# A change to a kernel

A Trainium2 kernel in raw Bass. Each change is traced through the code before it is run; then its result is given, and at the end why.

## The inputs

From the reference program:

~~~python
kernel_name = 'mk_macaron_d1_jaxref_r8_615368'
_drawn_inputs = setup_inputs
def setup_inputs(seed: int=0):
    np.random.seed(seed)
    _w = jnp.asarray
    def _L0_attn_setup():
        import jax, jax.numpy as jnp
        import numpy as np
        EPS = 1e-05
        NUM_HEADS = 16
        FEATURE_DIM = 16
        CHUNK = 64
        def _phi(x):
            f = x.shape[-1]
            return (x[..., :, None] * x[..., None, :]).reshape(*x.shape[:-1], f * f)
        key = jax.random.key(seed)
        ks = jax.random.split(key, 5)
        b, l, d = (4, 256, 128)
        h, f = (NUM_HEADS, FEATURE_DIM)
        hd = d // h
        scale = 0.02
        return {'hidden_states': jax.random.normal(ks[0], (b, l, d), jnp.float32), 'Wq': jax.random.normal(ks[1], (d, h * f), jnp.float32) * scale, 'Wk': jax.random.normal(ks[2], (d, h * f), jnp.float32) * scale, 'Wv': jax.random.normal(ks[3], (d, h * hd), jnp.float32) * scale, 'Wo': jax.random.normal(ks[4], (h * hd, d), jnp.float32) * scale}
    _L0_attn_in = _L0_attn_setup()
    def _L0_ffn_setup():
        import jax, jax.numpy as jnp
        import numpy as np
        K = 2
        CAP_FACTOR = 1.25
        key = jax.random.key(seed)
        ks = jax.random.split(key, 6)
        B, T, C, H, E = (8, 256, 128, 512, 8)
        return {'x': jax.random.normal(ks[0], (B, T, C), dtype=jnp.float32), 'Wr': jax.random.normal(ks[1], (C, E), dtype=jnp.float32) * 0.02, 'W1': jax.random.normal(ks[2], (E, C, H), dtype=jnp.float32) * 0.02, 'b1': jax.random.normal(ks[3], (E, H), dtype=jnp.float32) * 0.02, 'W2': jax.random.normal(ks[4], (E, H, C), dtype=jnp.float32) * 0.02, 'b2': jax.random.normal(ks[5], (E, C), dtype=jnp.float32) * 0.02}
    _L0_ffn_in = _L0_ffn_setup()
    _d = {'L0_attn_hidden_states': _L0_attn_in['hidden_states'], 'L0_attn_Wq': _L0_attn_in['Wq'], 'L0_attn_Wk': _L0_attn_in['Wk'], 'L0_attn_Wv': _L0_attn_in['Wv'], 'L0_attn_Wo': _L0_attn_in['Wo'], 'L0_ffn_Wr': _L0_ffn_in['Wr'], 'L0_ffn_W1': _L0_ffn_in['W1'], 'L0_ffn_b1': _L0_ffn_in['b1'], 'L0_ffn_W2': _L0_ffn_in['W2'], 'L0_ffn_b2': _L0_ffn_in['b2']}
    _x0 = _d['L0_attn_hidden_states']
    _d['L0_attn_hidden_states'] = jax.random.normal(jax.random.fold_in(jax.random.key(seed), 1), (8, 256, 128), dtype=_x0.dtype)
    del _x0
    return _d
def setup_inputs(seed=0):
    import zlib
    import numpy as np
    out = dict(_drawn_inputs(seed))
    spreads = {}
    factors = {'L0_attn_Wq': 6.404,
     'L0_attn_Wk': 6.228,
     'L0_attn_Wv': 4.762,
     'L0_attn_Wo': 4.704,
     'L0_ffn_Wr': 4.659,
     'L0_ffn_W1': 5.232,
     'L0_ffn_b1': 8.0,
     'L0_ffn_W2': 4.298,
     'L0_ffn_b2': 8.0}
    for name, (base, spread) in spreads.items():
        noise = np.random.default_rng([zlib.crc32(name.encode()), seed]).standard_normal(out[name].shape)
        drawn = base * np.exp(spread * noise) if base else spread * noise
        out[name] = jnp.asarray(drawn.astype(out[name].dtype))
    for name, factor in factors.items():
        out[name] = (out[name] * factor).astype(out[name].dtype)
    return out
~~~

## The kernel

This version passes the check below. Parts that the changes do not touch are left out, as marked.

~~~python
import concourse.bass as bass
from concourse import mybir
from contextlib import ExitStack
P = 128
B, T, C = 8, 256, 128
E, HID, K_TOP = 8, 512, 2
CAP = int(T / E * 1.25)
HEADS, F, HD = 16, 16, C // 16
TT = T // P
NT = B * TT
GB = 4
NG = B // GB
GT = GB * TT
SLOTS = E * CAP
KT = 3
SP_ = KT * P
GS = GB * CAP
HC = HID // P
NP = B // 2
PT = 2 * T
PTT = 2 * TT
LN_RING = 4
VW = 32
W1_RING = 7
WARM_UP = 24
LN_EPS = 1e-5
DEN_EPS = 1e-5
BIG = 1e30
HEAD_ORDER = [0, 2, 4, 6, 1, 3, 5, 7, 8, 10, 12, 14, 9, 11, 13, 15]
HALF = HEADS // 2
ROWS = 4 * F
LOADS = 6
A_RING = 6
ON_SCALAR = {("dph", 0, 0), ("dph", 0, 1), ("dph", 1, 0), ("dph", 1, 1), ("dpl", 0, 0), ("dpl", 1, 0),
             ("ot", 1, 0), ("v", 1), ("v", 2), ("v", 3), ("v", 6), ("v", 7),
             ("xe", 0), ("xe", 1), ("xe", 3), ("xe", 4), ("xe", 5)}
SPLIT_BEHIND = {("nm", 0, 1): 1, ("c2", 0, 0): 2, ("ps", 0, 0): 1, ("up", 0, 0, 0): 1, ("up", 0, 0, 1): 1,
                ("up", 0, 0, 2): 1, ("up", 0, 0, 3): 1}
MISC = ("wc", "rx", "rl", "bt", "xt", "lg", "ps", "ot", "pw", "dph", "dpl", "yt", "cb", "qk", "v", "ox", "oT", "wo")
def weave(main, *sides):
    behind = [[] for _ in main]
    for start, every, stages in sides:
        for j, stage in enumerate(stages):
            behind[min(int(start + j * every), len(main) - 1)].append(stage)
    out = []
    for entry, extra in zip(main, behind):
        out += entry + extra
    return out
def stage_order():
    def norm(which, pair):
        return [("ln1", which, pair), ("lnx", which, pair), ("ln2", which, pair)]
    def choose(l, g):
        return [("lg", l, g, 1), ("c1", l, g), ("c2", l, g), ("ps", l, g)]
    def spread(l, g):
        return [("sm", l, g), ("pw", l, g)] + [("ot", l, g, i) for i in range(GB)]
    def dispatch(l, g):
        return [(kind, l, g, i) for i in range(GB) for kind in ("dph", "dpl")]
    def combine(l, g):
        cb = [("cb", l, g, i) for i in range(GB)]
        if (l, g) == (1, NG - 1):
            return [("yt", l, g, 1), ("yt", l, g, 2), ("yl", l, g, 1), ("yt", l, g, 3), ("ca", l, g),
                    ("yl", l, g, 2), ("yl", l, g, 3)] + cb
        return [("yt", l, g, 1), ("yt", l, g, 2), ("yl", l, g, 1), ("yl", l, g, 2)] + cb
    def weigh(l, g):
        return [("yt", l, g, 0), ("yl", l, g, 0)]
    def heads(p):
        return [("qk", p, w, c) for w in range(2) for c in range(2)]
    def experts(l, g):
        main = [[("up", l, g, 0)]]
        for e in range(E):
            if e + 1 < E:
                main.append([("up", l, g, e + 1)])
            main.append([("down", l, g, e)])
        return main
    order = [("wc",), ("rx", 0), ("ln1", 0, 0), ("rx", 1), ("ln1", 0, 1), ("warm", 6, 0), ("rl", 0), ("nm", 0, 0),
             ("rl", 1), ("nm", 0, 1), ("warm", 30, 1), ("bt",)]
    c, d = choose(0, 0), dispatch(0, 0)
    order += c[1:3] + [("warm", 10, 2), c[3], ("warm", 8, 3)] + weave([[x] for x in d], (4, 1, norm(0, 2)))
    order += weave(experts(0, 0), (.5, .5, norm(0, 3)), (0, 1, [("xt", 0, 2), ("lg", 0, 1, 0)]), (3.5, 1, [("xt", 0, 3)]),
                   (4.5, 1, choose(0, 1)), (4.5, 2, [("ex", 0, 0), ("ex", 0, 1), ("sq", 0)]),
                   (11, 1, spread(0, 0)[:1]), (8, 1, dispatch(0, 1)), (12, 1, spread(0, 0)[1:4]),
                   (22, 0, [("yt", 0, 0, 0), ("ot", 0, 0, 2), ("yl", 0, 0, 0), ("ot", 0, 0, 3)]))
# ... lines 83 to 112 left out
    order += weave(experts(1, 1), (0, 1.5, combine(1, 0)), (3.5, 1, spread(1, 1)), (13, 1.5, weigh(1, 1)))
    order += combine(1, 1)
    return order
def macaron_program(nc, x_in, wq_in, wk_in, wv_in, wo_in, wr_in, w1_in, b1_in, w2_in, b2_in, out):
    f32, f16, i32 = mybir.dt.float32, mybir.dt.float16, mybir.dt.int32
    ALU, ACT, AX = mybir.AluOpType, mybir.ActivationFunctionType, mybir.AxisListType
    ORDER = stage_order()
    nth, seen, count_of = {}, {}, {}
    item = {}
    for s in ORDER:
        nth[s] = seen.get(s[0], 0)
        count_of[s] = dict(seen)
        seen[s[0]] = nth[s] + 1
        if s[0] in MISC:
            item[s] = len(item)
    def before(stage, kind):
        return count_of[stage].get(kind, 0)
    ctx = ExitStack()
    with ctx:
        def sb(name, shape, dt=f32):
            return ctx.enter_context(nc.sbuf_tensor(name, shape, dt))
        def sem(name):
            return ctx.enter_context(nc.semaphore(name))
# ... lines 136 to 149 left out
        lg = sb("lg", [P, GT, E])
# ... lines 151 to 165 left out
        xe = sb("xe", [P, 2, 2, E, GS], f16)
        hid = sb("hid", [P, 2, HC, GS])
# ... lines 168 to 171 left out
        w1 = sb("w1", [P, 2, E, HID], f16)
        w2 = sb("w2", [P, E, HC, C])
        biasT = sb("biasT", [P, E * HC + E])
        wsm = sb("wsm", [P, 2, 8 + 3 * 256 - 128], f16)
        wo = sb("wo", [P, C])
        qk16 = sb("qk16", [P, 2, 2, 2, 2, T], f16)
        stack = sb("stack", [P, 2, 2, HALF, T], f16)
        amat = sb("amat", [P, A_RING, 2, T + P])
        wsml = amat[:, 0, :, :].rearrange("p h c -> p (h c)")[:, 0:648]
        w1s = amat[:, 1:6, :, :].rearrange("p s h c -> p (s h c)")[:, 0:W1_RING * HID].rearrange("p (s c) -> p s c", c=HID)
        vst = sb("vst", [P, 4, TT, HEADS // 2, 2 * VW])
        xy = sb("xy", [P, 2, 2, T])
# ... lines 184 to 186 left out
        oT = sb("oT", [P, T])
        eps = sb("eps", [P, 1])
        warm = sb("warm", [P, 1])
# ... lines 190 to 195 left out
        iota_i = cand[:, :, :].rearrange("p t e -> p (t e)")[:, 0:CAP].bitcast(i32)
        rank_i = rest[:, 0, :].bitcast(i32)
        psS = ctx.enter_context(nc.psum_tensor("psS", [P, 4, 512], f32))
        psY = ctx.enter_context(nc.psum_tensor("psY", [P, 2, 512], f32))
        psM = ctx.enter_context(nc.psum_tensor("psM", [P, 2, 512], f32))
        scr = nc.dram_tensor("qk_parts", [NP, 2, 2, 2, 2, P, T], f16, kind="Internal").ap()
        x_loaded = [sem(f"x_loaded{c}") for c in range(4)]
        wr_loaded, wqkv_loaded = sem("wr_loaded"), sem("wqkv_loaded")
        bias_loaded = sem("bias_loaded")
        w1_loaded = [sem(f"w1_loaded{c}") for c in range(E)]
# ... lines 206 to 208 left out
        zeros_made = sem("zeros_made")
        wsm_hi, wsm_split = sem("wsm_hi"), sem("wsm_split")
        w1_hi, w1_split = sem("w1_hi"), sem("w1_split")
        bank_ready = [sem(f"bank_ready{c}") for c in range(2)]
        bank_taken = [sem(f"bank_taken{c}") for c in range(2)]
        var_ready, std_ready, x_split = sem("var_ready"), sem("std_ready"), sem("x_split")
        mean_made = sem("mean_made")
        nm_ready, first_hi, first_split = sem("nm_ready"), sem("first_hi"), sem("first_split")
# ... lines 217 to 219 left out
        h_ready, h_taken = sem("h_ready"), sem("h_taken")
        y_ready, y_taken = sem("y_ready"), sem("y_taken")
        yh_ready, yl_ready = sem("yh_ready"), sem("yl_ready")
        qk_hi = sem("qk_hi")
        qk_stored = [sem(f"qk_stored{c}") for c in range(4)]
        stack_loaded = [sem(f"stack_loaded{c}") for c in range(2)]
        s_ready, s_taken, a_ready = sem("s_ready"), sem("s_taken"), sem("a_ready")
        av_done, xy_taken = sem("av_done"), sem("xy_taken")
        dve_step, pool_step, act_step = sem("dve_step"), sem("pool_step"), sem("act_step")
        stored = sem("stored")
        units = [(l, g) for l in range(2) for g in range(NG)]
        def wait_ready(eng, stage):
            k = item[stage]
            eng.wait_ge(bank_ready[k % 2], k // 2 + 1)
        def wait_taken(eng, stage):
            k = item[stage]
            eng.wait_ge(bank_taken[k % 2], k // 2 + 1)
        def by_scalar(stage):
            return (stage[:2] if stage[0] in ("v", "xe") else stage[:3]) in ON_SCALAR
        def move(eng, dst, src):
            if eng is nc.scalar:
                return eng.activation(dst, src, ACT.Copy)
            return eng.tensor_copy(dst, src)
        def move_out(eng, s):
# ... lines 244 to 268 left out
            elif kind == "xe":
                _, b, half = s
                if b >= 2:
                    wait_ready(eng, ("ox", b - 2))
                eng.wait_ge(av_done, 4 * b + 2 * half + 2)
                move(eng, xy[:, b % 2, half, :], psY[:, half, 0:T]).then_inc(xy_taken, 1)
        def last_unit(stage):
            return stage[0] == "cb" and stage[1:3] == units[-1]
        def weighted(stage):
            _, l, g, k = stage
            if (l, g) == units[-1] and k >= KT - 1:
                half = k - (KT - 1)
                return KT - 1, slice(half * GB // 2, (half + 1) * GB // 2)
            return k, slice(0, GB)
        def weighted_in(stage):
            k, rows = weighted(stage)
            w = (rows.stop - rows.start) * P
            return (yp[:, nth[stage] % 2, 0:w].rearrange("p (b c) -> p b c", c=C),
                    y16[:, 0, rows, k * P:(k + 1) * P], y16[:, 1, rows, k * P:(k + 1) * P])
        def bank(stage):
            return psS[:, stage[3], :] if last_unit(stage) else psM[:, item[stage] % 2, :]
        def bank16(stage):
            return bank(stage).bitcast(f16)
        def taken(stage):
            return bank_taken[item[stage] % 2]
        def token_parts(which, p):
            if which == 1:
                return xa[:, :, :, :], xTa[:, :, :, :]
            q = slice(PTT * (p % 2), PTT * (p % 2 + 1))
            return xf[:, p // 2, :, q, :], xTf[:, :, q, :]
        def parity(l, g):
            return (l * NG + g) % 2
        WR, WQ, WV = slice(0, 8), (8, 264), 520
        def by_half(row, w, j):
            return row[:, WQ[w] + j * P:WQ[w] + (j + 1) * P].rearrange("p (f a c) -> p f a c", f=F, c=2)
        def from_heads(w, j):
            return wsml[:, WQ[w]:WQ[w] + 256].rearrange("p (a j c f) -> p j f a c", j=2, c=2, f=F)[:, j]
        def in_half(pair):
            return 4 * (pair // 4) + 2 * (pair % 2) + (pair % 4) // 2
        block = ctx.enter_context(nc.Block())
        @block.sync
        def _(sp):
            def load_x(c):
                sp.dma_start(x[:, 4 * c:4 * c + 4, :],
                             x_in[2 * c:2 * c + 2].rearrange("b (t p) c -> p (b t) c", p=P)).then_inc(x_loaded[c], 16)
            load_x(0)
            load_x(1)
            sp.dma_start(bias_rows[0:E * HC], b1_in.rearrange("e (h c) -> (e h) c", c=P)).then_inc(bias_loaded, 16)
            sp.dma_start(bias_rows[E * HC:], b2_in).then_inc(bias_loaded, 16)
            for e in range(E):
                if e >= W1_RING:
                    sp.wait_ge(w1_split, e - W1_RING + 1)
                sp.dma_start(w1s[:, e % W1_RING, :], w1_in[e]).then_inc(w1_loaded[e], 16)
                sp.dma_start(w2[:, e, :, :], w2_in[e].rearrange("(h p) c -> p h c", p=P)).then_inc(w2_loaded[e], 16)
                if e in (1, 2):
                    load_x(e + 1)
                elif e == 4:
                    sp.dma_start(wsml[:, 8:264], wq_in).then_inc(wqkv_loaded, 16)
                    sp.dma_start(wsml[:, 264:520], wk_in).then_inc(wqkv_loaded, 16)
                    sp.dma_start(wsml[:, 520:648], wv_in).then_inc(wqkv_loaded, 16)
                    sp.dma_start(wo[:, :], wo_in).then_inc(wo_loaded, 16)
            n_stored = 0
            for s in ORDER:
                if s[0] == "qk":
                    _, p, w, c = s
                    wait_taken(sp, s)
                    sp.dma_start(scr[p, w, c].rearrange("b a r t -> r (b a) t"),
                                 qk16[:, w, c, :, :, :]).then_inc(qk_stored[2 * w + c], 16)
                elif s[0] == "ld":
                    b = s[1]
                    p = b // 2
                    for c in range(4):
                        sp.wait_ge(qk_stored[c], 16 * (p + 1))
                    if b >= 2:
                        sp.wait_ge(s_ready, (b - 1) * HEADS // 2)
                    for j in range(2):
                        row = ROWS * j
                        q, k = scr[p, 0, j, b % 2], scr[p, 1, j, b % 2]
                        q = q.rearrange("a (f h) t -> (a f) (h t)", f=F).unsqueeze(1).broadcast_to([2 * F, 2, HALF * T])
                        k = k.rearrange("a (f h) t -> f a (h t)", f=F)
                        sp.dma_start(stack[row:row + ROWS, b % 2, 0, :, :], q).then_inc(stack_loaded[b % 2], 16)
                        for part in range(2):
                            r = row + 2 * F * part
                            sp.dma_start(stack[r:r + 2 * F, b % 2, 1, :, :], k).then_inc(stack_loaded[b % 2], 16)
                elif s[0] == "cb" and s[1] == 1:
                    _, _, g, i = s
                    wait_taken(sp, s)
                    b = g * GB + i
                    sp.dma_start(out[b].rearrange("(t p) c -> p t c", p=P),
                                 x[:, TT * b:TT * b + TT, :]).then_inc(stored, 16)
                    n_stored += 1
            sp.wait_ge(stored, 16 * n_stored)
        @block.gpsimd
        def _(pool):
            steps = [0]
            def link(ins):
                steps[0] += 1
                ins.then_inc(pool_step, 1)
                pool.wait_ge(pool_step, steps[0])
            pool.memset(eps[:, :], LN_EPS).then_inc(eps_made, 1)
            pool.memset(ident16[:, :], 0.0)
            pool.memset(ones16[:, :], 1.0).then_inc(ones_made, 1)
            pool.iota(iota_i, pattern=[[1, CAP]], base=1, channel_multiplier=0)
            pool.iota(rank_i, pattern=[[-1, E]], base=E, channel_multiplier=0)
            link(pool.memset(ident[:, :], 0.0))
            pool.memset(mean[:, :], 1.0 / P).then_inc(mean_made, 1)
            pool.affine_select(out=ident16[:, :], in_=ident16[:, :], pattern=[[-1, P]], compare_op=ALU.not_equal,
                               fill=1.0, base=0, channel_multiplier=1)
            pool.affine_select(out=ident[:, :], in_=ident[:, :], pattern=[[-1, P]], compare_op=ALU.not_equal,
                               fill=1.0, base=0, channel_multiplier=1)
            pool.affine_select(out=upper16[:, :], in_=ones16[:, :], pattern=[[1, P]], compare_op=ALU.is_gt,
                               fill=0.0, base=0, channel_multiplier=-1)
            pool.tensor_copy(iota[:, :], iota_i)
            pool.tensor_copy(rank[:, :], rank_i).then_inc(consts_made, 1)
            pool.memset(oh[:, :, :, SLOTS:], 0.0)
            pm = pmask[:, :].rearrange("p (b k a e) -> p b k a e", b=GB, k=KT, a=2)
            link(pool.memset(pmask[:, :], 1.0))
            link(pool.affine_select(out=pm, in_=pm, pattern=[[0, GB], [P, KT], [0, 2], [-CAP, E]],
                                    compare_op=ALU.is_ge, fill=0.0, base=0, channel_multiplier=1))
            last = pool.affine_select(out=pm, in_=pm, pattern=[[0, GB], [-P, KT], [0, 2], [CAP, E]],
                                      compare_op=ALU.is_gt, fill=0.0, base=CAP, channel_multiplier=-1)
            last.then_inc(consts_made, 1)
            pool.memset(yT[:, :, :, SLOTS:], 0.0).then_inc(zeros_made, 1)
            link(pool.memset(vst[:, :, :, :, :], 0.0))
            pool.memset(vst[:, :, :, :, 2 * HD:2 * HD + 1], 1.0)
            pool.memset(vst[:, :, :, :, VW + 2 * HD + 1:VW + 2 * HD + 2], 1.0).then_inc(zeros_made, 1)
            for p in range(2):
                pool.wait_ge(first_hi, p + 1)
                parts = token_parts(0, p)[0]
                pool.tensor_tensor(parts[:, 1], xn[:, p], parts[:, 0], ALU.subtract).then_inc(first_split, 1)
            pool.wait_ge(wsm_hi, 1)
            pool.tensor_tensor(wsm[:, 1, WR], wsml[:, WR], wsm[:, 0, WR], ALU.subtract).then_inc(wsm_split, 1)
            for e in range(E):
                if e == 2:
                    pool.wait_ge(oh_ready, GB)
                pool.wait_ge(w1_hi, e + 1)
                pool.tensor_tensor(w1[:, 1, e, :], w1s[:, e % W1_RING, :], w1[:, 0, e, :], ALU.subtract).then_inc(w1_split, 1)
            pool.wait_ge(wsm_hi, 2)
            for w in range(2):
                for j in range(2):
                    pool.tensor_tensor(by_half(wsm[:, 1, :], w, j), from_heads(w, j), by_half(wsm[:, 0, :], w, j), ALU.subtract)
            pool.tensor_tensor(wsm[:, 1, WV:], wsml[:, WV:], wsm[:, 0, WV:], ALU.subtract).then_inc(wsm_split, 1)
            for s in ORDER:
                if s[0] == "sc":
                    n = nth[s]
                    pool.wait_ge(s_taken, n + 1)
                    d = amat[:, n % A_RING, :, 0:2 * P].rearrange("p h (c t) -> p h c t", t=P)
                    pool.affine_select(out=d, in_=d, pattern=[[0, 2], [0, 2], [1, P]], compare_op=ALU.is_ge,
                                       fill=0.0, base=0, channel_multiplier=-1).then_inc(a_ready, 1)
        @block.scalar
        def _(act):
            act.dma_start(wsml[:, WR], wr_in).then_inc(wr_loaded, 16)
            act.wait_ge(eps_made, 1)
            act.activation(warm[:, :], eps[:, :], ACT.Sqrt)
            def split_w1(e):
                act.wait_ge(w1_loaded[e], 16)
                act.activation(w1[:, 0, e, :], w1s[:, e % W1_RING, :], ACT.Copy).then_inc(w1_hi, 1)
            n_w1 = 0
            for s in ORDER:
                kind = s[0]
                n = nth[s]
                if kind == "ln1":
# ... lines 431 to 459 left out
                elif kind == "up":
# ... lines 461 to 465 left out
                    for c in range(HC):
                        if c % 2 == 0:
                            act.wait_ge(h_ready, 2 * n + c // 2 + 1)
                        ins = act.activation(hid[:, n % 2, c, :], psS[:, 2 * (n % 2) + c // 2, (c % 2) * GS:(c % 2 + 1) * GS],
                                             ACT.Relu, bias=biasT[:, e * HC + c:e * HC + c + 1])
                    ins.then_inc(h_taken, 1)
                elif kind == "down":
                    _, l, g, e = s
                    if n == 0:
                        act.wait_ge(zeros_made, 1)
                    act.wait_ge(y_ready, n + 1)
                    act.activation(yT[:, parity(l, g), :, e * CAP:(e + 1) * CAP],
                                   psY[:, n % 2, 0:GS].rearrange("p (b c) -> p b c", b=GB), ACT.Identity,
                                   bias=biasT[:, E * HC + e:E * HC + e + 1]).then_inc(y_taken, 1)
                elif kind == "yt":
                    _, l, g, k = s
# ... lines 482 to 493 left out
                elif kind == "sc":
                    act.wait_ge(s_ready, n + 1)
                    if n >= A_RING:
                        act.wait_ge(av_done, (n - A_RING) // 2 + 1)
                    act.activation(amat[:, n % A_RING, :, :], psS[:, 2 * (n % 2):2 * (n % 2) + 2, 0:T + P], ACT.Square)\
                        .then_inc(s_taken, 1)
                elif kind == "oT":
                    wait_ready(act, s)
                    act.activation(oT[:, :], bank(s)[:, 0:T], ACT.Copy).then_inc(taken(s), 1)
                if s == ("bt",):
                    act.wait_ge(wr_loaded, 16)
                    act.activation(wsm[:, 0, WR], wsml[:, WR], ACT.Copy).then_inc(wsm_hi, 1)
                for _ in range(SPLIT_BEHIND.get(s, 0)):
                    split_w1(n_w1)
                    n_w1 += 1
                if s == ("up", 0, 0, 1):
                    act.wait_ge(wqkv_loaded, 48)
                    for w in range(2):
                        for j in range(2):
                            act.activation(by_half(wsm[:, 0, :], w, j), from_heads(w, j), ACT.Copy)
                    act.activation(wsm[:, 0, WV:], wsml[:, WV:], ACT.Copy).then_inc(wsm_hi, 1)
            assert n_w1 == E
        @block.vector
        def _(dve):
            steps = [0]
            def link(ins):
                steps[0] += 1
                ins.then_inc(dve_step, 1)
                dve.wait_ge(dve_step, steps[0])
            def over_experts(t):
                return t[:, :].unsqueeze(2).broadcast_to([P, GT, E])
            ranks = rank[:, :].unsqueeze(1).broadcast_to([P, GT, E])
            dve.wait_ge(consts_made, 1)
            for s in ORDER:
                kind = s[0]
                n = nth[s]
                if kind == "wc":
# ... lines 531 to 643 left out
                elif kind == "pw":
                    _, l, g = s
                    if n == 0:
                        dve.wait_ge(consts_made, 2)
                    wait_ready(dve, s)
                    pm = yp[:, 0, 0:GB * KT * 2 * E]
                    if before(s, "yt"):
                        dve.wait_ge(yl_ready, before(s, "yt"))
                    dve.tensor_tensor(pm, bank(s)[:, 0:GB * KT * 2 * E], pmask[:, :], ALU.mult).then_inc(taken(s), 1)
                    wait_taken(dve, s)
                    link(dve.tensor_reduce(pslot[:, parity(l, g), :], pm.rearrange("p (s a) -> p s a", a=2 * E), AX.X, ALU.add))
# ... lines 655 to 696 left out
        def _(pe):
            mm = pe.matmul
            def take_bank(stage):
                k = item[stage]
                if k >= 2:
                    pe.wait_ge(bank_taken[k % 2], k // 2)
            def three(dst, lhs, rhs):
                mm(dst, lhs(0), rhs(0), start=True, stop=False)
                mm(dst, lhs(0), rhs(1), start=False, stop=False)
                return mm(dst, lhs(1), rhs(0), start=False, stop=True)
# ... lines 707 to 715 left out
            def keep_warm(count):
                for _ in range(count):
                    mm(psS[:, 0, 0:P], ones16[:, :], ones16[:, :], start=True, stop=True)
            keep_warm(WARM_UP)
            pe.wait_ge(consts_made, 1)
            for s in ORDER:
                kind = s[0]
                n = nth[s]
                if kind in MISC:
                    if not last_unit(s):
                        take_bank(s)
                    m = bank(s)
                last = None
                if kind == "warm":
# ... lines 730 to 799 left out
                elif kind == "up":
# ... lines 801 to 805 left out
                            wait_taken(pe, ("dpl", l, g, i))
                    if n < E:
                        pe.wait_ge(w1_split, e + 1)
                    if n >= 2:
                        pe.wait_ge(h_taken, n - 1)
                    if before(s, "sc"):
                        pe.wait_ge(s_taken, before(s, "sc"))
                    for c in range(HC):
                        dst = psS[:, 2 * (n % 2) + c // 2, (c % 2) * GS:(c % 2 + 1) * GS]
                        ins = three(dst, lambda a: w1[:, a, e, c * P:(c + 1) * P], lambda a: xe[:, u, a, e, :])
                        if c % 2:
                            ins.then_inc(h_ready, 1)
                elif kind == "down":
                    _, l, g, e = s
                    pe.wait_ge(h_taken, n + 1)
                    if n < E:
                        pe.wait_ge(w2_loaded[e], 16)
                    if n >= 2:
                        pe.wait_ge(y_taken, n - 1)
                    if before(s, "xe"):
                        pe.wait_ge(xy_taken, before(s, "xe"))
                    for c in range(HC):
                        ins = mm(psY[:, n % 2, 0:GS], w2[:, e, c, :], hid[:, n % 2, c, :], start=(c == 0), stop=(c == HC - 1))
                    ins.then_inc(y_ready, 1)
                elif kind == "yt":
                    _, l, g, k = s
# ... lines 832 to 836 left out
                        last = pe.transpose(m[:, j * P:(j + 1) * P], yT[:, parity(l, g), i, k * P:(k + 1) * P], ident[:, :])
                elif kind == "ca":
                    pe.wait_ge(yl_ready, nth[("yl",) + s[1:3] + (1,)] + 1)
                    pe.wait_ge(h_taken, before(s, "up"))
                    u = parity(*s[1:3])
                    for i in range(GB):
                        wait_taken(pe, ("ot",) + s[1:3] + (i,))
# ... lines 844 to 866 left out
                elif kind == "sc":
                    _, b, pair = s
                    if pair == 0:
                        pe.wait_ge(stack_loaded[b % 2], LOADS * 16 * (b // 2 + 1))
                    if n >= 2:
                        pe.wait_ge(s_taken, n - 1)
                    else:
                        pe.wait_ge(h_taken, before(s, "up"))
                    h = in_half(pair)
                    for st in range(TT):
                        for j in range(2):
                            rows = slice(ROWS * j, ROWS * (j + 1))
                            d = psS[:, 2 * (n % 2) + j, :]
                            q, k = stack[rows, b % 2, 0, h, :], stack[rows, b % 2, 1, h, :]
                            if st == 0:
                                mm(d[:, P:P + T], k[:, 0:P], q, start=True, stop=True)
# ... lines 883 to 885 left out
                elif kind == "av":
                    _, b, q = s
                    half = q // 2
                    if q == 0:
                        wait_taken(pe, ("v", b))
                    pe.wait_ge(a_ready, 2 * n + 2)
                    if q % 2 == 0:
                        if b:
                            pe.wait_ge(xy_taken, 2 * (b - 1) + half + 1)
                        else:
                            pe.wait_ge(y_taken, before(s, "down"))
                    for st in range(TT):
                        for j in range(4):
                            h = HEAD_ORDER[4 * q + j]
                            col = VW * ((h % 8) // 2)
                            a = amat[:, (2 * n + j // 2) % A_RING, j % 2, :]
                            v = vst[:, b % 4, st, h // 2, VW * (h % 2):VW * (h % 2) + VW]
                            if st == 0:
                                mm(psY[col:col + VW, half, 0:T], v, a[:, P:P + T], start=(q % 2 == 0), stop=False)
                            else:
                                ins = mm(psY[col:col + VW, half, P:T], v, a[:, 0:P], start=False, stop=(q % 2 == 1))
                    ins.then_inc(av_done, 1)
                elif kind == "ox":
                    b = s[1]
                    pe.wait_ge(xy_taken, 2 * b + 2)
                    for t in range(TT):
                        for half in range(2):
                            o = (2 * t + half) * P
# ... lines 914 to 922 left out
                    for t in range(TT):
                        last = mm(m[:, t * P:(t + 1) * P], oT[:, t * P:(t + 1) * P], wo[:, :], start=True, stop=True)
                if kind in MISC:
                    last.then_inc(bank_ready[item[s] % 2], 1)
INPUTS = ["L0_attn_hidden_states", "L0_attn_Wq", "L0_attn_Wk", "L0_attn_Wv", "L0_attn_Wo",
          "L0_ffn_Wr", "L0_ffn_W1", "L0_ffn_b1", "L0_ffn_W2", "L0_ffn_b2"]
def kernel(**inputs):
    import numpy as np
    import concourse.bacc as bacc
    from concourse.bass_utils import run_bass_kernel_spmd
    nc = bacc.Bacc("TRN2", target_bir_lowering=False, num_devices=1)
    arrays, args = {}, []
    for name in INPUTS:
        a = np.ascontiguousarray(inputs[name])
        arrays[f"in_{name}"] = a
        args.append(nc.dram_tensor(f"in_{name}", a.shape, mybir.dt.from_np(a.dtype), kind="ExternalInput").ap())
    args.append(nc.dram_tensor("out", (B, T, C), mybir.dt.float32, kind="ExternalOutput").ap())
    macaron_program(nc, *args)
    return run_bass_kernel_spmd(nc, [arrays], core_ids=[0]).results[0]["out"]
~~~

## The check

Each version is built for the chip and then run in the instruction-level simulator with its race detector on. The run must end, and the outputs must be finite and agree with the reference within bounds. A version can fail by a data race, a semaphore race, a deadlock, NaN or inf, wrong values, a read of memory that it has not written, or a refusal by the build. The simulator fills memory that was never written with NaN and refuses most reads of bytes that still belong to an earlier tile.

## Change 1, to the kernel above

~~~diff
--- before.py
+++ after.py
@@ -31,11 +31,10 @@
 ROWS = 4 * F
 LOADS = 6
 A_RING = 6
+BANKS = 4
 ON_SCALAR = {("dph", 0, 0), ("dph", 0, 1), ("dph", 1, 0), ("dph", 1, 1), ("dpl", 0, 0), ("dpl", 1, 0),
              ("ot", 1, 0), ("v", 1), ("v", 2), ("v", 3), ("v", 6), ("v", 7),
              ("xe", 0), ("xe", 1), ("xe", 3), ("xe", 4), ("xe", 5)}
-SPLIT_BEHIND = {("nm", 0, 1): 1, ("c2", 0, 0): 2, ("ps", 0, 0): 1, ("up", 0, 0, 0): 1, ("up", 0, 0, 1): 1,
-                ("up", 0, 0, 2): 1, ("up", 0, 0, 3): 1}
 MISC = ("wc", "rx", "rl", "bt", "xt", "lg", "ps", "ot", "pw", "dph", "dpl", "yt", "cb", "qk", "v", "ox", "oT", "wo")
 def weave(main, *sides):
     behind = [[] for _ in main]
@@ -73,10 +72,10 @@
             main.append([("down", l, g, e)])
         return main
     order = [("wc",), ("rx", 0), ("ln1", 0, 0), ("rx", 1), ("ln1", 0, 1), ("warm", 6, 0), ("rl", 0), ("nm", 0, 0),
-             ("rl", 1), ("nm", 0, 1), ("warm", 30, 1), ("bt",)]
+             ("rl", 1), ("nm", 0, 1), ("w1", 0), ("warm", 30, 1), ("bt",), ("wr",)]
     c, d = choose(0, 0), dispatch(0, 0)
-    order += c[1:3] + [("warm", 10, 2), c[3], ("warm", 8, 3)] + weave([[x] for x in d], (4, 1, norm(0, 2)))
-    order += weave(experts(0, 0), (.5, .5, norm(0, 3)), (0, 1, [("xt", 0, 2), ("lg", 0, 1, 0)]), (3.5, 1, [("xt", 0, 3)]),
+    order += c[1:3] + [("w1", 1), ("w1", 2), ("warm", 10, 2), c[3], ("w1", 3), ("warm", 8, 3)] + weave([[x] for x in d], (4, 1, norm(0, 2)))
+    order += weave(experts(0, 0), (0, 0, [("w1", 4)]), (1, 2, [("w1", 5), ("w1", 6), ("w1", 7)]), (1, 0, [("wqkv",)]), (.5, .5, norm(0, 3)), (0, 1, [("xt", 0, 2), ("lg", 0, 1, 0)]), (3.5, 1, [("xt", 0, 3)]),
                    (4.5, 1, choose(0, 1)), (4.5, 2, [("ex", 0, 0), ("ex", 0, 1), ("sq", 0)]),
                    (11, 1, spread(0, 0)[:1]), (8, 1, dispatch(0, 1)), (12, 1, spread(0, 0)[1:4]),
                    (22, 0, [("yt", 0, 0, 0), ("ot", 0, 0, 2), ("yl", 0, 0, 0), ("ot", 0, 0, 3)]))
@@ -113,20 +112,55 @@
     order += weave(experts(1, 1), (0, 1.5, combine(1, 0)), (3.5, 1, spread(1, 1)), (13, 1.5, weigh(1, 1)))
     order += combine(1, 1)
     return order
+ON_ACT = ("wr", "w1", "wqkv", "ln1", "nm", "ex", "sq", "rx", "bt", "up", "down", "yt", "qk", "sc", "oT")
+ON_DVE = ("wc", "rl", "nm", "ln1", "lnx", "ln2", "xt", "lg", "c1", "c2", "sm", "ps", "pw", "yt", "yl", "cb", "qk", "ox", "wo")
+MOVED = ("ot", "dph", "dpl", "v", "xe")
+NOT_ON_PE = ("wr", "w1", "wqkv", "ln1", "nm", "lnx", "ln2", "c1", "c2", "sm", "ex", "sq", "yl", "xe", "ld")
+def by_scalar(stage):
+    return (stage[:2] if stage[0] in ("v", "xe") else stage[:3]) in ON_SCALAR
+def stage_orders():
+    order = stage_order()
+    on_pe = [s for s in order if s[0] not in NOT_ON_PE]
+    on_act = [s for s in order if s[0] in ON_ACT or s[0] in MOVED and by_scalar(s)]
+    on_dve = [s for s in order if s[0] in ON_DVE or s[0] in MOVED and not by_scalar(s)]
+    on_sp = [s for s in order if s[0] in ("qk", "ld") or s[0] == "cb" and s[1] == 1]
+    return on_pe, on_act, on_dve, on_sp
+def share_banks(on_pe):
+    free = list(range(BANKS))
+    last, count = {}, {}
+    bank_of, prior, use = {}, {}, {}
+    for s in on_pe:
+        if s[0] == "av" and s[2] % 2:
+            bank_of[s] = bank_of[("av", s[1], s[2] - 1)]
+            free.append(bank_of[s])
+        elif s[0] in MISC + ("down", "av"):
+            if s[0] == "cb" and s[1:3] == (1, NG - 1):
+                b = BANKS + s[3]
+            else:
+                b = free.pop(0)
+                prior[s] = last.get(b)
+                last[b] = s
+                if s[0] != "av":
+                    free.append(b)
+            bank_of[s] = b
+            if s[0] in MISC:
+                use[s] = count.get(b, 0)
+                count[b] = use[s] + 1
+    return bank_of, prior, use
 def macaron_program(nc, x_in, wq_in, wk_in, wv_in, wo_in, wr_in, w1_in, b1_in, w2_in, b2_in, out):
     f32, f16, i32 = mybir.dt.float32, mybir.dt.float16, mybir.dt.int32
     ALU, ACT, AX = mybir.AluOpType, mybir.ActivationFunctionType, mybir.AxisListType
-    ORDER = stage_order()
-    nth, seen, count_of = {}, {}, {}
-    item = {}
-    for s in ORDER:
-        nth[s] = seen.get(s[0], 0)
-        count_of[s] = dict(seen)
-        seen[s[0]] = nth[s] + 1
-        if s[0] in MISC:
-            item[s] = len(item)
-    def before(stage, kind):
-        return count_of[stage].get(kind, 0)
+    PE_ORDER, ACT_ORDER, DVE_ORDER, SP_ORDER = stage_orders()
+    nth = {}
+    for on_engine in (PE_ORDER, ACT_ORDER, DVE_ORDER, SP_ORDER):
+        seen = {}
+        for s in on_engine:
+            place = nth.setdefault(s, seen.get(s[0], 0))
+            seen[s[0]] = place + 1
+    bank_of, prior, use = share_banks(PE_ORDER)
+    wide = [s for s in PE_ORDER if s[0] in ("up", "sc")]
+    def before(on_engine, stage, kind):
+        return sum(s[0] == kind for s in on_engine[:on_engine.index(stage)])
     ctx = ExitStack()
     with ctx:
         def sb(name, shape, dt=f32):
@@ -196,8 +230,7 @@
         iota_i = cand[:, :, :].rearrange("p t e -> p (t e)")[:, 0:CAP].bitcast(i32)
         rank_i = rest[:, 0, :].bitcast(i32)
         psS = ctx.enter_context(nc.psum_tensor("psS", [P, 4, 512], f32))
-        psY = ctx.enter_context(nc.psum_tensor("psY", [P, 2, 512], f32))
-        psM = ctx.enter_context(nc.psum_tensor("psM", [P, 2, 512], f32))
+        psB = ctx.enter_context(nc.psum_tensor("psB", [P, BANKS, 512], f32))
         scr = nc.dram_tensor("qk_parts", [NP, 2, 2, 2, 2, P, T], f16, kind="Internal").ap()
         x_loaded = [sem(f"x_loaded{c}") for c in range(4)]
         wr_loaded, wqkv_loaded = sem("wr_loaded"), sem("wqkv_loaded")
@@ -209,8 +242,8 @@
         zeros_made = sem("zeros_made")
         wsm_hi, wsm_split = sem("wsm_hi"), sem("wsm_split")
         w1_hi, w1_split = sem("w1_hi"), sem("w1_split")
-        bank_ready = [sem(f"bank_ready{c}") for c in range(2)]
-        bank_taken = [sem(f"bank_taken{c}") for c in range(2)]
+        bank_ready = [sem(f"bank_ready{c}") for c in range(BANKS + GB)]
+        bank_taken = [sem(f"bank_taken{c}") for c in range(BANKS + GB)]
         var_ready, std_ready, x_split = sem("var_ready"), sem("std_ready"), sem("x_split")
         mean_made = sem("mean_made")
         nm_ready, first_hi, first_split = sem("nm_ready"), sem("first_hi"), sem("first_split")
@@ -229,13 +262,13 @@
         stored = sem("stored")
         units = [(l, g) for l in range(2) for g in range(NG)]
         def wait_ready(eng, stage):
-            k = item[stage]
-            eng.wait_ge(bank_ready[k % 2], k // 2 + 1)
+            eng.wait_ge(bank_ready[bank_of[stage]], use[stage] + 1)
         def wait_taken(eng, stage):
-            k = item[stage]
-            eng.wait_ge(bank_taken[k % 2], k // 2 + 1)
-        def by_scalar(stage):
-            return (stage[:2] if stage[0] in ("v", "xe") else stage[:3]) in ON_SCALAR
+            eng.wait_ge(bank_taken[bank_of[stage]], use[stage] + 1)
+        def wide_slot(stage):
+            return 2 * (wide.index(stage) % 2)
+        def half_bank(b, half):
+            return bank_of[("av", b, 2 * half)]
         def move(eng, dst, src):
             if eng is nc.scalar:
                 return eng.activation(dst, src, ACT.Copy)
@@ -271,7 +304,7 @@
                 if b >= 2:
                     wait_ready(eng, ("ox", b - 2))
                 eng.wait_ge(av_done, 4 * b + 2 * half + 2)
-                move(eng, xy[:, b % 2, half, :], psY[:, half, 0:T]).then_inc(xy_taken, 1)
+                move(eng, xy[:, b % 2, half, :], psB[:, half_bank(b, half), 0:T]).then_inc(xy_taken, 1)
         def last_unit(stage):
             return stage[0] == "cb" and stage[1:3] == units[-1]
         def weighted(stage):
@@ -286,11 +319,11 @@
             return (yp[:, nth[stage] % 2, 0:w].rearrange("p (b c) -> p b c", c=C),
                     y16[:, 0, rows, k * P:(k + 1) * P], y16[:, 1, rows, k * P:(k + 1) * P])
         def bank(stage):
-            return psS[:, stage[3], :] if last_unit(stage) else psM[:, item[stage] % 2, :]
+            return psS[:, stage[3], :] if last_unit(stage) else psB[:, bank_of[stage], :]
         def bank16(stage):
             return bank(stage).bitcast(f16)
         def taken(stage):
-            return bank_taken[item[stage] % 2]
+            return bank_taken[bank_of[stage]]
         def token_parts(which, p):
             if which == 1:
                 return xa[:, :, :, :], xTa[:, :, :, :]
@@ -328,7 +361,7 @@
                     sp.dma_start(wsml[:, 520:648], wv_in).then_inc(wqkv_loaded, 16)
                     sp.dma_start(wo[:, :], wo_in).then_inc(wo_loaded, 16)
             n_stored = 0
-            for s in ORDER:
+            for s in SP_ORDER:
                 if s[0] == "qk":
                     _, p, w, c = s
                     wait_taken(sp, s)
@@ -408,7 +441,7 @@
                 for j in range(2):
                     pool.tensor_tensor(by_half(wsm[:, 1, :], w, j), from_heads(w, j), by_half(wsm[:, 0, :], w, j), ALU.subtract)
             pool.tensor_tensor(wsm[:, 1, WV:], wsml[:, WV:], wsm[:, 0, WV:], ALU.subtract).then_inc(wsm_split, 1)
-            for s in ORDER:
+            for s in PE_ORDER:
                 if s[0] == "sc":
                     n = nth[s]
                     pool.wait_ge(s_taken, n + 1)
@@ -420,11 +453,7 @@
             act.dma_start(wsml[:, WR], wr_in).then_inc(wr_loaded, 16)
             act.wait_ge(eps_made, 1)
             act.activation(warm[:, :], eps[:, :], ACT.Sqrt)
-            def split_w1(e):
-                act.wait_ge(w1_loaded[e], 16)
-                act.activation(w1[:, 0, e, :], w1s[:, e % W1_RING, :], ACT.Copy).then_inc(w1_hi, 1)
-            n_w1 = 0
-            for s in ORDER:
+            for s in ACT_ORDER:
                 kind = s[0]
                 n = nth[s]
                 if kind == "ln1":
@@ -466,7 +495,7 @@
                     for c in range(HC):
                         if c % 2 == 0:
                             act.wait_ge(h_ready, 2 * n + c // 2 + 1)
-                        ins = act.activation(hid[:, n % 2, c, :], psS[:, 2 * (n % 2) + c // 2, (c % 2) * GS:(c % 2 + 1) * GS],
+                        ins = act.activation(hid[:, n % 2, c, :], psS[:, wide_slot(s) + c // 2, (c % 2) * GS:(c % 2 + 1) * GS],
                                              ACT.Relu, bias=biasT[:, e * HC + c:e * HC + c + 1])
                     ins.then_inc(h_taken, 1)
                 elif kind == "down":
@@ -475,7 +504,7 @@
                         act.wait_ge(zeros_made, 1)
                     act.wait_ge(y_ready, n + 1)
                     act.activation(yT[:, parity(l, g), :, e * CAP:(e + 1) * CAP],
-                                   psY[:, n % 2, 0:GS].rearrange("p (b c) -> p b c", b=GB), ACT.Identity,
+                                   bank(s)[:, 0:GS].rearrange("p (b c) -> p b c", b=GB), ACT.Identity,
                                    bias=biasT[:, E * HC + e:E * HC + e + 1]).then_inc(y_taken, 1)
                 elif kind == "yt":
                     _, l, g, k = s
@@ -495,24 +524,24 @@
                     act.wait_ge(s_ready, n + 1)
                     if n >= A_RING:
                         act.wait_ge(av_done, (n - A_RING) // 2 + 1)
-                    act.activation(amat[:, n % A_RING, :, :], psS[:, 2 * (n % 2):2 * (n % 2) + 2, 0:T + P], ACT.Square)\
+                    act.activation(amat[:, n % A_RING, :, :], psS[:, wide_slot(s):wide_slot(s) + 2, 0:T + P], ACT.Square)\
                         .then_inc(s_taken, 1)
                 elif kind == "oT":
                     wait_ready(act, s)
                     act.activation(oT[:, :], bank(s)[:, 0:T], ACT.Copy).then_inc(taken(s), 1)
-                if s == ("bt",):
+                elif kind == "wr":
                     act.wait_ge(wr_loaded, 16)
                     act.activation(wsm[:, 0, WR], wsml[:, WR], ACT.Copy).then_inc(wsm_hi, 1)
-                for _ in range(SPLIT_BEHIND.get(s, 0)):
-                    split_w1(n_w1)
-                    n_w1 += 1
-                if s == ("up", 0, 0, 1):
+                elif kind == "w1":
+                    e = s[1]
+                    act.wait_ge(w1_loaded[e], 16)
+                    act.activation(w1[:, 0, e, :], w1s[:, e % W1_RING, :], ACT.Copy).then_inc(w1_hi, 1)
+                elif kind == "wqkv":
                     act.wait_ge(wqkv_loaded, 48)
                     for w in range(2):
                         for j in range(2):
                             act.activation(by_half(wsm[:, 0, :], w, j), from_heads(w, j), ACT.Copy)
                     act.activation(wsm[:, 0, WV:], wsml[:, WV:], ACT.Copy).then_inc(wsm_hi, 1)
-            assert n_w1 == E
         @block.vector
         def _(dve):
             steps = [0]
@@ -524,7 +553,7 @@
                 return t[:, :].unsqueeze(2).broadcast_to([P, GT, E])
             ranks = rank[:, :].unsqueeze(1).broadcast_to([P, GT, E])
             dve.wait_ge(consts_made, 1)
-            for s in ORDER:
+            for s in DVE_ORDER:
                 kind = s[0]
                 n = nth[s]
                 if kind == "wc":
@@ -647,8 +676,8 @@
                         dve.wait_ge(consts_made, 2)
                     wait_ready(dve, s)
                     pm = yp[:, 0, 0:GB * KT * 2 * E]
-                    if before(s, "yt"):
-                        dve.wait_ge(yl_ready, before(s, "yt"))
+                    if before(DVE_ORDER, s, "yt"):
+                        dve.wait_ge(yl_ready, before(DVE_ORDER, s, "yt"))
                     dve.tensor_tensor(pm, bank(s)[:, 0:GB * KT * 2 * E], pmask[:, :], ALU.mult).then_inc(taken(s), 1)
                     wait_taken(dve, s)
                     link(dve.tensor_reduce(pslot[:, parity(l, g), :], pm.rearrange("p (s a) -> p s a", a=2 * E), AX.X, ALU.add))
@@ -697,9 +726,24 @@
         def _(pe):
             mm = pe.matmul
             def take_bank(stage):
-                k = item[stage]
-                if k >= 2:
-                    pe.wait_ge(bank_taken[k % 2], k // 2)
+                user = prior[stage]
+                if user is None:
+                    return
+                if user[0] == "down":
+                    pe.wait_ge(y_taken, nth[user] + 1)
+                elif user[0] == "av":
+                    pe.wait_ge(xy_taken, nth[("xe", user[1], user[2] // 2)] + 1)
+                else:
+                    wait_taken(pe, user)
+            def take_wide(stage):
+                i = wide.index(stage)
+                if i < 2:
+                    return
+                user = wide[i - 2]
+                if user[0] == "up":
+                    pe.wait_ge(h_taken, nth[user] + 1)
+                else:
+                    pe.wait_ge(s_taken, nth[user] + 1)
             def three(dst, lhs, rhs):
                 mm(dst, lhs(0), rhs(0), start=True, stop=False)
                 mm(dst, lhs(0), rhs(1), start=False, stop=False)
@@ -718,12 +762,12 @@
                     mm(psS[:, 0, 0:P], ones16[:, :], ones16[:, :], start=True, stop=True)
             keep_warm(WARM_UP)
             pe.wait_ge(consts_made, 1)
-            for s in ORDER:
+            for s in PE_ORDER:
                 kind = s[0]
                 n = nth[s]
+                if s in prior and not last_unit(s):
+                    take_bank(s)
                 if kind in MISC:
-                    if not last_unit(s):
-                        take_bank(s)
                     m = bank(s)
                 last = None
                 if kind == "warm":
@@ -806,12 +850,9 @@
                             wait_taken(pe, ("dpl", l, g, i))
                     if n < E:
                         pe.wait_ge(w1_split, e + 1)
-                    if n >= 2:
-                        pe.wait_ge(h_taken, n - 1)
-                    if before(s, "sc"):
-                        pe.wait_ge(s_taken, before(s, "sc"))
+                    take_wide(s)
                     for c in range(HC):
-                        dst = psS[:, 2 * (n % 2) + c // 2, (c % 2) * GS:(c % 2 + 1) * GS]
+                        dst = psS[:, wide_slot(s) + c // 2, (c % 2) * GS:(c % 2 + 1) * GS]
                         ins = three(dst, lambda a: w1[:, a, e, c * P:(c + 1) * P], lambda a: xe[:, u, a, e, :])
                         if c % 2:
                             ins.then_inc(h_ready, 1)
@@ -820,12 +861,8 @@
                     pe.wait_ge(h_taken, n + 1)
                     if n < E:
                         pe.wait_ge(w2_loaded[e], 16)
-                    if n >= 2:
-                        pe.wait_ge(y_taken, n - 1)
-                    if before(s, "xe"):
-                        pe.wait_ge(xy_taken, before(s, "xe"))
                     for c in range(HC):
-                        ins = mm(psY[:, n % 2, 0:GS], w2[:, e, c, :], hid[:, n % 2, c, :], start=(c == 0), stop=(c == HC - 1))
+                        ins = mm(bank(s)[:, 0:GS], w2[:, e, c, :], hid[:, n % 2, c, :], start=(c == 0), stop=(c == HC - 1))
                     ins.then_inc(y_ready, 1)
                 elif kind == "yt":
                     _, l, g, k = s
@@ -837,7 +874,8 @@
                         last = pe.transpose(m[:, j * P:(j + 1) * P], yT[:, parity(l, g), i, k * P:(k + 1) * P], ident[:, :])
                 elif kind == "ca":
                     pe.wait_ge(yl_ready, nth[("yl",) + s[1:3] + (1,)] + 1)
-                    pe.wait_ge(h_taken, before(s, "up"))
+                    pe.wait_ge(h_taken, before(PE_ORDER, s, "up"))
+                    pe.wait_ge(s_taken, before(PE_ORDER, s, "sc"))
                     u = parity(*s[1:3])
                     for i in range(GB):
                         wait_taken(pe, ("ot",) + s[1:3] + (i,))
@@ -868,15 +906,12 @@
                     _, b, pair = s
                     if pair == 0:
                         pe.wait_ge(stack_loaded[b % 2], LOADS * 16 * (b // 2 + 1))
-                    if n >= 2:
-                        pe.wait_ge(s_taken, n - 1)
-                    else:
-                        pe.wait_ge(h_taken, before(s, "up"))
+                    take_wide(s)
                     h = in_half(pair)
                     for st in range(TT):
                         for j in range(2):
                             rows = slice(ROWS * j, ROWS * (j + 1))
-                            d = psS[:, 2 * (n % 2) + j, :]
+                            d = psS[:, wide_slot(s) + j, :]
                             q, k = stack[rows, b % 2, 0, h, :], stack[rows, b % 2, 1, h, :]
                             if st == 0:
                                 mm(d[:, P:P + T], k[:, 0:P], q, start=True, stop=True)
@@ -889,11 +924,6 @@
                     if q == 0:
                         wait_taken(pe, ("v", b))
                     pe.wait_ge(a_ready, 2 * n + 2)
-                    if q % 2 == 0:
-                        if b:
-                            pe.wait_ge(xy_taken, 2 * (b - 1) + half + 1)
-                        else:
-                            pe.wait_ge(y_taken, before(s, "down"))
                     for st in range(TT):
                         for j in range(4):
                             h = HEAD_ORDER[4 * q + j]
@@ -901,9 +931,9 @@
                             a = amat[:, (2 * n + j // 2) % A_RING, j % 2, :]
                             v = vst[:, b % 4, st, h // 2, VW * (h % 2):VW * (h % 2) + VW]
                             if st == 0:
-                                mm(psY[col:col + VW, half, 0:T], v, a[:, P:P + T], start=(q % 2 == 0), stop=False)
+                                mm(psB[col:col + VW, half_bank(b, half), 0:T], v, a[:, P:P + T], start=(q % 2 == 0), stop=False)
                             else:
-                                ins = mm(psY[col:col + VW, half, P:T], v, a[:, 0:P], start=False, stop=(q % 2 == 1))
+                                ins = mm(psB[col:col + VW, half_bank(b, half), P:T], v, a[:, 0:P], start=False, stop=(q % 2 == 1))
                     ins.then_inc(av_done, 1)
                 elif kind == "ox":
                     b = s[1]
@@ -923,7 +953,7 @@
                     for t in range(TT):
                         last = mm(m[:, t * P:(t + 1) * P], oT[:, t * P:(t + 1) * P], wo[:, :], start=True, stop=True)
                 if kind in MISC:
-                    last.then_inc(bank_ready[item[s] % 2], 1)
+                    last.then_inc(bank_ready[bank_of[s]], 1)
 INPUTS = ["L0_attn_hidden_states", "L0_attn_Wq", "L0_attn_Wk", "L0_attn_Wv", "L0_attn_Wo",
           "L0_ffn_Wr", "L0_ffn_W1", "L0_ffn_b1", "L0_ffn_W2", "L0_ffn_b2"]
 def kernel(**inputs):
~~~

### Trace

1. The diff in order.
   - Constants: `BANKS = 4` is added and `SPLIT_BEHIND` is removed.
   - `stage_order`: stages `("w1", e)`, `("wr",)` and `("wqkv",)` now sit in the order.
   - Per-engine orders: `stage_orders()` filters one list each for PE, ACT, DVE and SP. `nth` is counted inside each list, and `before` takes a list.
   - `share_banks`: `down`, `av` and the MISC stages, except the last `cb` stages, share four psB banks through a FIFO free list.
   - Semaphores: `bank_ready` and `bank_taken` grow to 8 each.
   - Helpers: `wide_slot` places `up` and `sc` in psS, and `half_bank` places the `av` halves.
   - ACT: split stages become explicit kinds, and `up`, `down` and `sc` read the new locations.
   - PE: `take_bank` and `take_wide` replace the waits on `h_taken`, `s_taken`, `y_taken` and `xy_taken` in `up`, `down`, `sc` and `av`. `ca` gains an `s_taken` wait.

2. Space. psS has 4 banks and psB has 4, together 8 banks of 2 KiB per partition. The total is the same as 4+2+2, and no SBUF tensor changes.

3. Do the W1 splits keep their order and count? They stand as `w1` 0 after `nm 0 1`, 1 and 2 after `c2`, and 3 after `ps`. `experts` gives main[0]=up0, main[1]=up1, main[3]=up2 and main[5]=up3. Side `(0, 0, [("w1", 4)])` lands behind up0, and `(1, 2, ...)` puts 5, 6 and 7 behind up1, up2 and up3. `wqkv` lands behind up1 after `w1` 5. That matches the removed table, with eight splits, and `("wr",)` follows `bt`. The copy into `w1[:, 0, e, :]` still waits for `w1_loaded[e]`. This closes.

4. Does psS rotate safely? `wide` lists `up` and `sc` in PE order, with slot `2 * (i % 2)`. For i=0 and 1 there is no wait, and only PE warm-up matmuls precede. For i=2 the user is `wide[0]`, an `up`, with `h_taken >= 1`. At a change from `up` to `sc`, the first `sc` waits for the `up` two places earlier, and the second for the last `up`. All `h_taken` and `s_taken` increments come from ACT, and `nth` of both kinds comes from the full PE list. `ca` waits for all earlier `up` and `sc` stages. This closes.

5. Are counts for MISC stages right? `use[s]` counts MISC uses per bank, excluding `down` and `av`, which do not increment `bank_ready` or `bank_taken`. If MISC, down, MISC use bank 2, the down waits for `bank_taken[2] >= 1`. The second MISC waits for `y_taken >= nth[down]+1` and then has use 1. ACT and DVE increments to one `bank_taken` therefore remain ordered. The last `cb` stages use semaphores 4 to 7 and psS banks 0 to 3. This closes.

6. Does `down` wait on the right count? Every `down` is in both the PE and ACT lists. `nth` is the full count, set first from PE, and ACT alone increments `y_taken`. Bank reuse after a `down` is covered.

7. Does bank reuse after an `av` half wait on the right count? The line is `pe.wait_ge(xy_taken, nth[("xe", user[1], user[2] // 2)] + 1)`. `xy_taken` is one semaphore, incremented by `move(...).then_inc(xy_taken, 1)` on whichever engine runs the `xe`. `xe` is in `NOT_ON_PE`, so PE does not give it a number. ACT holds `xe` for b = 0, 1, 3, 4, 5, and DVE holds b = 2, 6, 7. Each list starts `seen` from zero.

8. By hand, needed count against the count waited for:
   - xe(0,0): needs 1, waits 1. xe(1,1): needs 4, waits 4. Both agree.
   - xe(2,0): DVE index 0, needs 5, waits 1. xe(2,1): needs 6, waits 2.
   - xe(3,0): ACT index 4, needs 7, waits 5. xe(3,1): needs 8, waits 6.
   - xe(4,0): needs 9, waits 7. xe(5,1): needs 12, waits 10.
   - xe(6,0): DVE index 2, needs 13, waits 3. xe(7,1): needs 16, waits 6.

   From b=2 on, the wait passes on increments that belong to earlier batches. The removed `av` wait used `2 * (b - 1) + half + 1`, the global number.

9. Is the missing order supplied by something else? After `av(b,1)` its bank X goes to the end of the list, say [B, C, D, X]. `av(b,2)` takes and holds B. Two MISC stages may take C and D, and the third takes X. For half 1, X returns after four allocations. An intervening `ox(b)` waits for `xy_taken, 2 * b + 2` and would close the gap if it comes before the reuse. The attention part of `stage_order` is partly left out, so the distance cannot be counted. `xy` has two slots and `xe(b)` waits only for `ox(b-2)`, which allows `ox(b)` to run late. Stages `oT`, `wo`, `v` and `qk` are all bank users that can stand between.

10. What happens at such a reuse? PE starts a matmul into X with `start=True` while DVE may still read `psB[:, half_bank(2, half), 0:T]` for `xe(2, half)`. A PE write and a VectorE read of one bank and quadrant collide, and the Trainium skill's PSUM page says the hardware neither stalls nor arbitrates. `xe` on DVE waits for `av_done`, which orders it after the `av`, not before the next writer. DVE's queue may be behind with other work at that point.

11. Could the semaphore itself be raced as well? The old `av(3,0)` waited for xe(2,0), which kept DVE's increments before ACT's for b=3. That wait is removed. If `ox(2)` stands after `av(3,1)`, ACT's xe(3,0) can help reach 6 while DVE's xe(2,1) is pending. This also depends on the omitted order, and it needs a longer lag than the bank reuse.

12. Do weak waits hang? A threshold below the true number is always reached, so step 8 gives no deadlock. The `av` accumulation stays in one bank across its two q stages, since the bank is withheld from `free` between them. Values would be right on schedules where `xe` happens to be early.

13. Weighing. The wide slots, the `down` waits, the MISC counts and the splits close. The fault is the per-engine `nth` of `xe` compared with a semaphore counted across ACT and DVE, first wrong at b=2. An `ox` placed before every reuse could hide it, which leaves some chance of a pass. The likely first report is an unordered PSUM access between a PE write and the `xe` read. A semaphore race on `xy_taken` ranks second.

Verdict before the run: it fails with a data race (chance of passing: 20 in 100).

### Result

The version failed with a data race.

~~~text
PsumBankConflict: PSUM bank conflict (core 0): PE WRITE(psB) and the earlier DVE READ(psB) both use PSUM bank 5, partitions 0-31, and nothing orders them: the earlier instruction is DVE instruction #231 and engine PE is only synchronized with DVE instructions through #230.
Prior Instruction I-1565 : DVE TensorCopy wait:S[av_done]>=12 out=[dt.float32@xy_set+256:[[1024, 128], [1, 256]]] in=[dt.float32@psB_set+512:[[2048, 128], [1, 256]]]  update:S[xy_taken]++1
Current Instruction I-3199 :  PE Matmult wait:S[bank_taken2]>=19 out=[dt.float32@psB_set+512:[[2048, 128], [1, 512]]] in=[dt.float16@xTa_set:[[1024, 128], [1, 512]], dt.float16@wsm_set+264:[[1296, 128], [1, 128]]] start_tensor_calc=True stop_tensor_calc=False tile_size=(128, 128) tile_position=(0, 0) 
~~~

## Trying a fix

Steps 7 to 10 found it. DVE's `av_done>=12` gives b=2, half=1: `xe(2,1)`, reading bank 5, psB 1. The PE Matmult overwrites it. Step 8's needed 6 became 2. Each engine's `xe` needs its own semaphore, matching per-engine `nth` and removing step 11's cross-engine race; `ox` follows.

~~~diff
--- before.py
+++ after.py
@@ -258,5 +258,5 @@
         stack_loaded = [sem(f"stack_loaded{c}") for c in range(2)]
         s_ready, s_taken, a_ready = sem("s_ready"), sem("s_taken"), sem("a_ready")
-        av_done, xy_taken = sem("av_done"), sem("xy_taken")
+        av_done, xy_taken = sem("av_done"), [sem(f"xy_taken{c}") for c in range(2)]
         dve_step, pool_step, act_step = sem("dve_step"), sem("pool_step"), sem("act_step")
         stored = sem("stored")
@@ -305,5 +305,5 @@
                     wait_ready(eng, ("ox", b - 2))
                 eng.wait_ge(av_done, 4 * b + 2 * half + 2)
-                move(eng, xy[:, b % 2, half, :], psB[:, half_bank(b, half), 0:T]).then_inc(xy_taken, 1)
+                move(eng, xy[:, b % 2, half, :], psB[:, half_bank(b, half), 0:T]).then_inc(xy_taken[by_scalar(s)], 1)
         def last_unit(stage):
             return stage[0] == "cb" and stage[1:3] == units[-1]
@@ -733,5 +733,6 @@
                     pe.wait_ge(y_taken, nth[user] + 1)
                 elif user[0] == "av":
-                    pe.wait_ge(xy_taken, nth[("xe", user[1], user[2] // 2)] + 1)
+                    xe = ("xe", user[1], user[2] // 2)
+                    pe.wait_ge(xy_taken[by_scalar(xe)], nth[xe] + 1)
                 else:
                     wait_taken(pe, user)
@@ -938,5 +939,5 @@
                 elif kind == "ox":
                     b = s[1]
-                    pe.wait_ge(xy_taken, 2 * b + 2)
+                    pe.wait_ge(xy_taken[by_scalar(("xe", b, 1))], nth[("xe", b, 1)] + 1)
                     for t in range(TT):
                         for half in range(2):
~~~

The name `xe` would shadow the tensor only inside `take_bank`, which does not read it. For `xe(2,1)` PE now waits for 2 on DVE's own semaphore, exactly its increment; both halves of a batch share an engine, so `ox` is covered. One semaphore is added. A left-out use of `xy_taken` would break the build, and another weakened order may still be hidden, but a pass is likely. Chance of passing: 82 in 100.

The patched version passed the check.

The run confirms that an exact wait per engine closes the fault and that nothing else failed; the patched version was not run on a chip. This is a cure: each threshold names just the `xe` whose read must end, and no part of the change is given up. The new `ox` wait names only half 1. It covers half 0 if the left-out order puts half 0 first, as step 8 numbers them; both halves share an engine. No run tested that hunk alone.

## Why change 1 failed

A threshold counts only its own semaphore's increments: the number and the semaphore must count the same set of increments. That follows from the code. The Trainium skill's PSUM page supplies the other half, that two engines on one bank and quadrant need an order.

Before the change, `psY` served only `down` and `av`, and both waited for `xy_taken` by global number, while every MISC stage wrote elsewhere. The shared `psB` list put MISC writers behind `av` banks and left `take_bank` as their guard. A chip is exposed too: by the same page an overlap raises `PSUM_COLLISION`, and the colliding reader mostly gets wrong data.

The trace in hindsight. Steps 7 and 8 decided it, and every pair of counts in step 8 recounts correctly.

Step 11 is false in "which kept DVE's increments before ACT's for b=3". The old `av(3,0)` waited for 2·2+0+1 = 5, which covers `xe(2,0)` only. The count 6 was awaited at `av(3,2)` and at `ox(2)`, whose place is in left-out lines, while ACT's `xe(3,0)` needs only `ox(1)` and `av_done` 14, which is reached after `av(3,1)`.

Steps 9 and 11 rested on the left-out stage order. The result settles step 9: a bank user, by its operands `xTa` and `wsm` at 264 likely a `qk`, reused the bank before any wait covered the read. No run showed the semaphore race of step 11. The patched version cannot have it, since each `xy_taken` semaphore has one incrementing engine.

To carry over. When a change replaces one global stage order by per-engine orders, check for every wait that the number and the semaphore count the same set of increments, above all for stages split between two engines.
